# A change to a kernel

A Trainium2 kernel in raw Bass. Each change is traced through the code before it is run; then its result is given, and at the end why.

## The inputs

The reference program's inputs, by name, type and shape:

~~~text
x: float32 [16, 256, 512]
ctx_2048: float32 [16, 256, 512]
mask_BxS2_bf1: bool [16, 256]
L0_xattn_theta_w: float32 [128, 256]
L0_xattn_theta_b: float32 [128]
L0_xattn_phi_w: float32 [128, 256]
L0_xattn_phi_b: float32 [128]
L0_xattn_g_w: float32 [128, 256]
L0_xattn_g_b: float32 [128]
L0_xattn_w_w: float32 [256, 128]
L0_xattn_w_b: float32 [256]
L0_xattn_bn_gamma: float32 [256]
L0_xattn_bn_beta: float32 [256]
L0_xattn_bn_mean: float32 [256]
L0_xattn_bn_var: float32 [256]
L1_xattn_Wq: float32 [512, 512]
L1_xattn_Wk: float32 [512, 512]
L1_xattn_Wv: float32 [512, 512]
L1_xattn_Wo: float32 [512, 512]
L1_xattn_ln_gamma: float32 [512]
L1_xattn_ln_beta: float32 [512]
L1_xattn_gate: float32 [1]
~~~

## The kernel

This version passes the check below. Parts that the changes do not touch are left out, as marked.

~~~python
from contextlib import ExitStack
import concourse.bass as bass
from concourse import mybir
F32 = mybir.dt.float32
F32R = mybir.dt.float32r
U8 = mybir.dt.uint8
ALU = mybir.AluOpType
ACT = mybir.ActivationFunctionType
AX = mybir.AxisListType
P = 128
LN_EPS = 1e-5
BN_EPS = 1e-5
def two_layer_cross_attention(
    nc, x, ctx2, mask, wpgT, thT, ww, cols, pgb, wkT, wqT, wvT, woT, mask_bias, out,
):
    B, C, N = x.shape
    CI = thT.shape[1]
    H = 16
    DH = N // H
    KC = C // P
    KN = N // P
    G = H // 4
    RQ = 3 * DH
    R_MASK, R_M = RQ, RQ + 1
    R_ALL = RQ + 3
    SCALE = float(DH) ** -0.5
    assert C == 256 and N == 512 and CI == P and DH == 32
    V_THB, V_GAM, V_BET, V_MEAN, V_VAR, V_WB, V_LG, V_LB, V_GATE = 0, 1, 3, 5, 7, 9, 11, 15, 19
    NV = 20
    with ExitStack() as ctx:
        def sb(name, shape, dt=F32):
            return ctx.enter_context(nc.sbuf_tensor(name, shape, dt))
        def bank(name):
            return ctx.enter_context(nc.psum_tensor(name, [P, 512], F32))
        per = {}
        def sem(name, each_sample):
            s = ctx.enter_context(nc.semaphore(name))
            per[name] = each_sample
            return (s, name)
        def after(eng, s, sample, k):
            value = per[s[1]] * sample + k
            if isinstance(value, int) and value <= 0:
                return
            eng.wait_ge(s[0], value)
        def after_plain(eng, s, sample, k):
            if not isinstance(sample, int):
                eng.wait_ge(vec_in[0], 48)
            after(eng, s, sample, k)
        wpg = sb("wpg", [P, 2, KC, 2 * CI], F32R)
        thw = sb("thw", [P, 2, KC, CI], F32R)
# ... lines 51 to 55 left out
        vec = sb("vec", [P, NV])
# ... lines 57 to 76 left out
        ths = sb("ths", [P, 2, N], F32R)
        x1 = sb("x1", [P, KC, N])
        res = sb("res", [P, KC, N])
        a32 = sb("a32", [P, KN, C])
        kst = sb("kst", [P, H, C], F32R)
        qst = sb("qst", [P, H, C], F32R)
# ... lines 83 to 87 left out
        mx = sb("mx", [P, 2, H])
# ... lines 89 to 97 left out
        aT = cs[:, :, :].rearrange("p a (k t) -> p a k t", k=KN)
        xk = xs[:, :, :].rearrange("p a (k n) -> p a k n", k=KC)
        ck = cs[:, :, :].rearrange("p a (k n) -> p a k n", k=KC)
        gpv = gp[:, :].rearrange("p (m w a c) -> p m w a c", m=KN, w=2, a=2)
        qs = gp[:, :].rearrange("p (a g t) -> p a g t", a=2, g=G)
        ST = [bank("ST0"), bank("ST1")]
        PV = bank("PV")
        CB = [bank("C0"), bank("C1")]
        DB = [bank("D0"), bank("D1")]
        EB = bank("E")
        SB = DB + ST
        vec_in = sem("vec_in", 0)
        stage_in = [sem(f"stage_in{i}", 0) for i in range(6)]
        const_done = sem("const_done", 0)
        stack_set = sem("stack_set", 0)
        ident_set = sem("ident_set", 0)
        qst_set = sem("qst_set", 0)
# ... lines 115 to 126 left out
        wwT_done = sem("wwT_done", 0)
        bias_stored = sem("bias_stored", 0)
        HALF_IN = (2 * 5 + 1) * 16
# ... lines 130 to 139 left out
        pg32_done, pgH_done, pgL_done = sem("pg32_done", 2), sem("pgH_done", 2), sem("pgL_done", 2)
        thH_done, thL_done = sem("thH_done", 1), sem("thL_done", 1)
        a32_done, aH_done, aL_done = sem("a32_done", 4), sem("aH_done", 2), sem("aL_done", 2)
        m32_done, MH_done, ML_done = sem("m32_done", 2), sem("MH_done", 1), sem("ML_done", 1)
        AH_done, AL_done = sem("AH_done", 1), sem("AL_done", 1)
# ... lines 145 to 148 left out
        max_done, mH_done, mL_done = sem("max_done", H), sem("mH_done", 2), sem("mL_done", 2)
        pts_done = sem("pts_done", H)
        exp_done, rec_done, o32_done = sem("exp_done", H), sem("rec_done", G), sem("o32_done", G)
        oH_done, oL_done, out_done = sem("oH_done", 2), sem("oL_done", 2), sem("out_done", 2)
# ... lines 153 to 168 left out
        CUT = [sum(len(stage[m]) for m in range(n + 1)) for n in range(4)]
        big = [(wk, wkT), (wq, wqT), (wv, wvT), (wo, woT)]
        STN = [8 * (k // 8) + 2 * (k % 4) + (k % 8) // 4 for k in range(H)]
# ... lines 172 to 174 left out
            def load_c(s):
                after_plain(sp, aT_full, s, 0)
                sp.dma_start(cin[:, :, :], ctx2[s].rearrange("(k p) n -> p k n", p=P)).then_inc(c_in[0], 16)
            def load_x(s):
                after_plain(sp, x1_done, s, 0)
                after_plain(sp, xL_done, s, 0)
                sp.dma_start(xin[:, :, :], x[s].rearrange("(k p) n -> p k n", p=P)).then_inc(x_in[0], 16)
            def low_rows(s, half, dst, low, row, done):
                after_plain(sp, done, s, half + 1)
                d = dst[:, :, :].rearrange("p (f j g) t -> p f j g t", f=2, j=4)
                for j in range(4):
                    sp.dma_start(d[row:row + DH, half, j, :, :].bitcast(F32),
                                 low[DH * j:DH * j + DH, 2 * half:2 * half + 2, :].bitcast(F32)
                                 ).then_inc(half_in[half][0], 16)
            def high_again(s, half, dst, row, moved):
                after_plain(sp, moved[half], s, 4)
                sp.dma_start(dst[row:row + DH, 8 * half:8 * half + 8, :].bitcast(F32),
                             dst[0:DH, 8 * half:8 * half + 8, :].bitcast(F32)).then_inc(half_in[half][0], 16)
            def stack_k(s, half):
                after_plain(sp, ST_full, s, 8 * half - 8)
                if isinstance(s, int) and s == 0 and half == 0:
                    sp.wait_ge(bias_stored[0], 16)
                    sp.wait_ge(stack_set[0], 1)
                sp.dma_start(kst[R_MASK:R_MASK + 1, 8 * half:8 * half + 8, :].bitcast(F32),
                             mask_bias[s].rearrange("(o n) -> o n", o=1).unsqueeze(1).to_broadcast([1, 8, C])
                             ).then_inc(half_in[half][0], 16)
                low_rows(s, half, kst, ks[:, 1, :, :], 2 * DH, KL_done)
                high_again(s, half, kst, DH, k_moved)
            def stack_q(s, half):
                low_rows(s, half, qst, qs[:, 1, :, :], DH, QL_done)
                high_again(s, half, qst, 2 * DH, q_moved)
            def load_weight(n):
                for k0, k1, place in stage[n]:
                    sp.dma_start(place, big[n][1][k0 * P:k1 * P, :].rearrange("(k p) n -> p k n", p=P)
                                 ).then_inc(stage_in[n][0], 16)
# ... lines 210 to 225 left out
            def turn(cb, nb, pb):
                if pb is not None and cb is not None:
                    load_c(pb)
                if nb is not None:
                    stack_k(nb, 0)
                    if pb is not None:
                        load_x(pb)
                    stack_q(nb, 0)
                    stack_k(nb, 1)
                    stack_q(nb, 1)
                    for half in range(2):
                        for a, s in enumerate((mH_done, mL_done)):
                            after_plain(sp, s, nb, half + 1)
                            sp.dma_start(qst[R_M + a:R_M + a + 1, 8 * half:8 * half + 8, :].bitcast(F32),
                                         mrow[:, a, :].bitcast(F32)).then_inc(mrow_in[0], 16)
                if cb is not None:
                    after_plain(sp, out_done, cb, 2)
                    sp.dma_start(out[cb].rearrange("(k p) n -> p k n", p=P), res[:, :, :]).then_inc(stored[0], 16)
# ... lines 244 to 258 left out
            def make_rstd(s):
                after(pool, ve_done, s, 1)
                pool.tensor_tensor(rstd[:, :], var_eps[:, :], neg_half[:, :], ALU.pow).then_inc(rstd_done[0], 1)
                after(pool, rstd_done, s, 1)
                after(pool, nmean_done, s, 1)
                pool.tensor_tensor(nshift[:, :], nmean[:, :], rstd[:, :], ALU.mult).then_inc(shift_done[0], 1)
            def x_low(s):
                after(pool, xH_done, s, 1)
                pool.tensor_tensor(xs[:, 1, :], xin[:, :, :].rearrange("p k n -> p (k n)"),
                                   xs[:, 0, :].bitcast(F32), ALU.subtract).then_inc(xL_done[0], 1)
            def c_low(s):
                after(pool, cH_done, s, 1)
                pool.tensor_tensor(cs[:, 1, :], cin[:, :, :].rearrange("p k n -> p (k n)"),
                                   cs[:, 0, :].bitcast(F32), ALU.subtract).then_inc(cL_done[0], 1)
# ... lines 273 to 279 left out
            def phi_g_low(s):
                for i in range(2):
                    after(pool, pgH_done, s, i + 1)
                    src = pg32[:, 2 * i:2 * i + 2, :].rearrange("p m (w c) -> p m w c", w=2)
                    pool.tensor_tensor(gpv[:, 2 * i:2 * i + 2, :, 1, :], src,
                                       gpv[:, 2 * i:2 * i + 2, :, 0, :].bitcast(F32),
                                       ALU.subtract).then_inc(pgL_done[0], 1)
            def cut_low(n):
                pool.wait_ge(w_high[0], CUT[n])
                w = big[n][0]
                for k0, k1, place in stage[n]:
                    pool.tensor_tensor(w[:, 1, k0:k1, :], place, w[:, 0, k0:k1, :].bitcast(F32),
                                       ALU.subtract).then_inc(w_low[0], 1)
            phi_g_low(0)
            def turn(cb, nb, pb):
                def out_low(i):
                    after(pool, oH_done, cb, i + 1)
                    pool.tensor_tensor(os_[:, 1, 2 * i:2 * i + 2, :], o32[:, 2 * i:2 * i + 2, :],
                                       os_[:, 0, 2 * i:2 * i + 2, :].bitcast(F32),
                                       ALU.subtract).then_inc(oL_done[0], 1)
                if cb is None:
                    for n in range(1, 4):
                        cut_low(n)
                else:
                    for k in range(H if nb is not None else 0):
                        after(pool, exp_done, cb, k + 1)
                        if k % 4 == 0:
                            after(pool, PV_full, cb, k // 4)
                        pool.tensor_tensor(pts[:, k % 4, :], pt[:, k % 8, 0:C], pt[:, k % 8, C:2 * C],
                                           ALU.add).then_inc(pts_done[0], 1)
                        if k == 11:
                            out_low(0)
                    if nb is None:
                        out_low(0)
                    out_low(1)
                if pb is not None:
                    make_rstd(pb)
                    c_low(pb)
                    x_low(pb)
                    phi_g_low(pb)
# ... lines 320 to 326 left out
        def _(act):
            def x_high(s):
                after(act, x_in, s, 16)
                after(act, Q_full, s, 0)
                act.activation(xs[:, 0, :], xin[:, :, :].rearrange("p k n -> p (k n)"), ACT.Copy).then_inc(xH_done[0], 1)
            def c_high(s):
                after(act, c_in, s, 16)
                after(act, V_full, s, 0)
                act.activation(cs[:, 0, :], cin[:, :, :].rearrange("p k n -> p (k n)"), ACT.Copy).then_inc(cH_done[0], 1)
            def normalise(s):
                after(act, cH_done, s, 1)
                after(act, cL_done, s, 1)
                after(act, rstd_done, s, 1)
                after(act, shift_done, s, 1)
                for k in range(KC):
                    act.activation(cin[:, k, :], cin[:, k, :], ACT.Identity, bias=nshift[:, k:k + 1],
                                   scale=rstd[:, k:k + 1]).then_inc(xhat_done[0], 1)
            def theta_high(s):
                after(act, th_full, s, 1)
                act.activation(ths[:, 0, :], EB[:, :], ACT.Identity,
                               bias=vec[:, V_THB:V_THB + 1]).then_inc(thH_done[0], 1)
            def a_transposed_out(s, cb):
                after(act, aL_done, s, 0)
                if cb is not None:
                    after(act, oL_done, cb, 2)
                for d in range(KN):
                    if d % 2 == 0:
                        after(act, aT_full, s, d // 2 + 1)
                    act.activation(a32[:, d, :], DB[d // 2][:, (d % 2) * C:(d % 2) * C + C], ACT.Identity,
                                   bias=vec[:, V_LB + d:V_LB + d + 1],
                                   scale=vec[:, V_LG + d:V_LG + d + 1]).then_inc(a32_done[0], 1)
                    if d % 2:
                        after(act, a32_done, s, d + 1)
                        after(act, pg_full, s, 2)
                        act.activation(aT[:, 0, d - 1:d + 1, :], a32[:, d - 1:d + 1, :], ACT.Copy
                                       ).then_inc(aH_done[0], 1)
            def cut_high(n):
                act.wait_ge(stage_in[n][0], 16 * len(stage[n]))
                for k0, k1, place in stage[n]:
                    act.activation(big[n][0][:, 0, k0:k1, :], place, ACT.Copy).then_inc(w_high[0], 1)
            c_high(0)
            x_high(0)
            act.wait_ge(vec_in[0], 48)
            act.activation(gate_t[:, :], vec[:, V_GATE:V_GATE + 1], ACT.Tanh).then_inc(gate_done[0], 1)
            normalise(0)
            cut_high(0)
            a_transposed_out(0, None)
            def turn(cb, nb, pb):
                TB = ST if nb is not None else ST + DB
                def exp(k):
                    if cb is None:
                        return
                    if k % 4 == 0:
                        after(act, PV_full, cb, max(k // 4 - 1, 0))
                    if k == 0 and isinstance(cb, int) and cb == 0:
                        act.wait_ge(w_low[0], CUT[3] - 1)
                    after(act, ST_full, cb, k + 1)
                    act.activation(pt[:, k % 8, :], TB[k % len(TB)][:, :], ACT.Exp, scale=SCALE).then_inc(exp_done[0], 1)
                def keep_x1():
                    after(act, stored, cb, 0)
                    after(act, x1_done, cb, 2)
                    act.activation(res[:, :, :], x1[:, :, :], ACT.Copy).then_inc(res_done[0], 1)
                def high(full, bank_, dst, i, done, free, free_k):
                    after(act, free, nb, free_k)
                    after(act, full, nb, i + 1)
                    act.activation(dst[:, 0, 2 * i:2 * i + 2, :], bank_[:, :].rearrange("p (a t) -> p a t", a=2),
                                   ACT.Copy).then_inc(done[0], 1)
# ... lines 394 to 396 left out
                def move(dst, src, half, j, done, moved):
                    after(act, ST_full, nb, 8 * half - 8)
                    after(act, done, nb, half + 1)
                    n = 8 * half + 2 * j
                    act.activation(dst[0:DH, n:n + 2, :], src[DH * j:DH * j + DH, 0, 2 * half:2 * half + 2, :].bitcast(F32),
                                   ACT.Copy).then_inc(moved[half][0], 1)
                k_move = lambda half, j: move(kst, ks, half, j, KH_done, k_moved)
                q_move = lambda half, j: move(qst, qs, half, j, QH_done, q_moved)
                def values(i):
                    if cb is not None:
                        after(act, PV_full, cb, 4)
                    after(act, V_full, nb, i + 1)
                    act.activation(vt[:, i, :], CB[i][:, :], ACT.Copy).then_inc(V_done[0], 1)
                S1, S2 = nb is not None, cb is not None
                exp(0)
                if S1:
                    theta_high(nb)
                exp(1)
                if S1:
                    if cb is None:
                        cut_high(1)
                        cut_high(2)
                exp(2)
# ... lines 420 to 456 left out
                if S1:
                    values(1)
                if pb is not None:
                    x_high(pb)
                    normalise(pb)
                    a_transposed_out(pb, cb)
            turn(None, 0, 1)
            turn(0, 1, 2)
            with act.Fori(1, B - 2) as i:
                turn(i, i + 1, i + 2)
            turn(B - 2, B - 1, None)
            turn(B - 1, None, None)
        @block.vector
        def _(dve):
            def stats(s):
                after(dve, c_in, s, 16)
                for k in range(KC):
                    dve.bn_stats(st6[:, k, :], cin[:, k, :]).then_inc(st6_done[0], 1)
                after(dve, st6_done, s, KC)
                dve.tensor_tensor(mv[:, :, 0], st6[:, :, 1], st6[:, :, 4], ALU.add).then_inc(mv_done[0], 1)
                dve.tensor_tensor(mv[:, :, 1], st6[:, :, 1], st6[:, :, 4], ALU.subtract).then_inc(mv_done[0], 1)
                dve.tensor_tensor(ve[:, :], st6[:, :, 2], st6[:, :, 5], ALU.add).then_inc(mv_done[0], 1)
                after(dve, mv_done, s, 3)
                dve.tensor_scalar(nmean[:, :], mv[:, :, 0], -0.5, None, ALU.mult).then_inc(nmean_done[0], 1)
                dve.tensor_scalar(ve2[:, :], ve[:, :], 1.0 / N, LN_EPS, ALU.mult, ALU.add).then_inc(mv_done[0], 1)
                dve.scalar_tensor_tensor(out=dsq[:, :], in0=mv[:, :, 1], scalar=0.25, in1=mv[:, :, 1],
                                         op0=ALU.mult, op1=ALU.mult).then_inc(mv_done[0], 1)
                after(dve, mv_done, s, 5)
                dve.tensor_tensor(var_eps[:, :], ve2[:, :], dsq[:, :], ALU.add).then_inc(ve_done[0], 1)
            def theta_low(s):
                after(dve, thH_done, s, 1)
                dve.scalar_tensor_tensor(out=ths[:, 1, :], in0=EB[:, :], scalar=vec[:, V_THB:V_THB + 1],
                                         in1=ths[:, 0, :].bitcast(F32), op0=ALU.add,
                                         op1=ALU.subtract).then_inc(thL_done[0], 1)
            def phi_g_high(s, i):
                after(dve, pgL_done, s, 0)
                after(dve, pg_full, s, i + 1)
                dve.tensor_tensor(pg32[:, 2 * i:2 * i + 2, :], CB[i][:, :].rearrange("p (m n) -> p m n", m=2),
                                  bias_pg[:, :].unsqueeze(1).to_broadcast([P, 2, 2 * CI]), ALU.add
                                  ).then_inc(pg32_done[0], 1)
                after(dve, pg32_done, s, i + 1)
                dve.tensor_copy(gpv[:, 2 * i:2 * i + 2, :, 0, :],
                                pg32[:, 2 * i:2 * i + 2, :].rearrange("p m (w c) -> p m w c", w=2)
                                ).then_inc(pgH_done[0], 1)
            dve.memset(qst[RQ:P, :, :].bitcast(F32), 1.0).then_inc(qst_set[0], 1)
            stats(0)
            dve.wait_ge(stage_in[4][0], 16)
            dve.tensor_copy(wpg[:, 0, :, :], s_wpg).then_inc(small_high[0], 1)
            dve.wait_ge(small_high[0], 1)
            dve.tensor_tensor(wpg[:, 1, :, :], s_wpg, wpg[:, 0, :, :].bitcast(F32), ALU.subtract).then_inc(small_low[0], 1)
            after(dve, cH_done, 0, 1)
            dve.tensor_tensor(cs[:, 1, :], cin[:, :, :].rearrange("p k n -> p (k n)"),
                              cs[:, 0, :].bitcast(F32), ALU.subtract).then_inc(cL_done[0], 1)
            dve.wait_ge(vec_in[0], 48)
            dve.tensor_scalar(bn_scale[:, :], vec[:, V_VAR:V_VAR + KC], BN_EPS, None, ALU.add).then_inc(setup_bn[0], 1)
            dve.tensor_scalar(rec[0:B, :], mask8[:, :], 1.0, 3e38, ALU.subtract, ALU.mult).then_inc(mask_done[0], 1)
            dve.wait_ge(mask_done[0], 1)
            dve.tensor_scalar(mask_row[:, :], rec[0:B, :], 1e3, None, ALU.mult).then_inc(setup_v[0], 1)
            dve.wait_ge(stage_in[5][0], 32)
            dve.tensor_copy(thw[:, 0, :, :], s_th).then_inc(small_high[0], 1)
            dve.wait_ge(small_high[0], 2)
            dve.tensor_tensor(thw[:, 1, :, :], s_th, thw[:, 0, :, :].bitcast(F32), ALU.subtract).then_inc(small_low[0], 1)
            dve.wait_ge(setup_g[0], 1)
            dve.tensor_tensor(bn_scale[:, :], bn_tmp[:, :], vec[:, V_GAM:V_GAM + KC], ALU.mult).then_inc(setup_bn[0], 1)
            dve.tensor_tensor(bn_shift[:, :], vec[:, V_WB:V_WB + KC], vec[:, V_MEAN:V_MEAN + KC],
                              ALU.subtract).then_inc(setup_bn[0], 1)
            dve.wait_ge(setup_bn[0], 3)
            dve.tensor_tensor(bn_tmp[:, :], bn_shift[:, :], bn_scale[:, :], ALU.mult).then_inc(setup_bn[0], 1)
# ... lines 525 to 527 left out
            dve.wait_ge(setup_bn[0], 4)
            dve.tensor_tensor(bn_shift[:, :], bn_tmp[:, :], vec[:, V_BET:V_BET + KC], ALU.add).then_inc(setup_bn[0], 1)
            dve.wait_ge(wwT_full[0], 1)
            dve.tensor_copy(wwT[:, 0, :], EB[:, 0:C]).then_inc(wwT_done[0], 1)
            dve.wait_ge(wwT_done[0], 1)
            dve.tensor_tensor(wwT[:, 1, :], EB[:, 0:C], wwT[:, 0, :].bitcast(F32), ALU.subtract).then_inc(wwT_done[0], 1)
            phi_g_high(0, 0)
            phi_g_high(0, 1)
            dve.wait_ge(w_high[0], 1)
            dve.tensor_tensor(wk[:, 1, :, :], stage[0][0][2], wk[:, 0, :, :].bitcast(F32), ALU.subtract).then_inc(wk_low[0], 1)
            dve.wait_ge(gate_done[0], 1)
            def turn(cb, nb, pb):
                def low(done_h, bank_, dst, hi, i, s, done):
                    after(dve, done_h, s, i + 1)
                    dve.tensor_tensor(dst, bank_[:, :].rearrange("p (a t) -> p a t", a=2), hi.bitcast(F32),
                                      ALU.subtract).then_inc(done[0], 1)
                AB = [PV] if nb is not None else [PV, EB]
                def attended(g):
                    if cb is None:
                        return
                    if g == 0:
                        if nb is not None:
                            after(dve, aL_done, nb, 2)
                        after(dve, oL_done, cb, 0)
                    after(dve, PV_full, cb, g + 1)
                    if len(AB) > 1:
                        after(dve, o32_done, cb, g)
                    src = AB[g % len(AB)]
                    dve.reciprocal(rec[:, :], src[:, C:2 * C]).then_inc(rec_done[0], 1)
                    after(dve, rec_done, cb, g + 1)
                    dve.tensor_tensor(o32[:, g, :], src[:, 0:C], rec[:, :], ALU.mult).then_inc(o32_done[0], 1)
                    if g % 2:
                        i = g // 2
                        after(dve, O_full, cb, 0)
                        after(dve, o32_done, cb, g + 1)
                        dve.tensor_copy(os_[:, 0, g - 1:g + 1, :], o32[:, g - 1:g + 1, :]).then_inc(oH_done[0], 1)
                if nb is not None:
                    for i in range(2):
                        after(dve, aH_done, nb, i + 1)
                        dve.tensor_tensor(aT[:, 1, 2 * i:2 * i + 2, :], a32[:, 2 * i:2 * i + 2, :],
                                          aT[:, 0, 2 * i:2 * i + 2, :].bitcast(F32), ALU.subtract).then_inc(aL_done[0], 1)
                    theta_low(nb)
                    after(dve, M_full, nb, 1)
                    dve.tensor_scalar(m32[:, 0, :], PV[:, 0:P], 1.0 / N, None, ALU.mult).then_inc(m32_done[0], 1)
                    after(dve, m32_done, nb, 1)
                    dve.scalar_tensor_tensor(out=m32[:, 1, :], in0=PV[:, P:2 * P], scalar=1.0 / N, in1=m32[:, 0, :],
                                             op0=ALU.mult, op1=ALU.add).then_inc(m32_done[0], 1)
                    after(dve, m32_done, nb, 2)
                    dve.tensor_copy(ms[:, 0, :], m32[:, 1, :]).then_inc(MH_done[0], 1)
                    after(dve, MH_done, nb, 1)
                    dve.tensor_tensor(ms[:, 1, :], m32[:, 1, :], ms[:, 0, :].bitcast(F32),
                                      ALU.subtract).then_inc(ML_done[0], 1)
                    after(dve, A_full, nb, 1)
                    dve.tensor_copy(as_[:, 0, :], EB[:, 0:C]).then_inc(AH_done[0], 1)
                    after(dve, AH_done, nb, 1)
                    dve.tensor_tensor(as_[:, 1, :], EB[:, 0:C], as_[:, 0, :].bitcast(F32),
                                      ALU.subtract).then_inc(AL_done[0], 1)
                k_low = lambda i: low(KH_done, DB[i], ks[:, 1, 2 * i:2 * i + 2, :], ks[:, 0, 2 * i:2 * i + 2, :],
                                      i, nb, KL_done)
# ... lines 587 to 590 left out
                def sum_x1():
                    if cb is not None:
                        after(dve, res_done, cb, 1)
                    for i in range(KC):
                        after(dve, wy_full, nb, i + 1)
                        dve.scalar_tensor_tensor(out=x1[:, i, :], in0=CB[i][:, :], scalar=bn_shift[:, i:i + 1],
                                                 in1=xin[:, i, :], op0=ALU.add, op1=ALU.add).then_inc(x1_done[0], 1)
                def maximum(n):
                    after(dve, pre_full, nb, n + 1)
                    dve.tensor_reduce(mx[:, :, n], SB[n % 4][:, :].rearrange("p (a s) -> p a s", a=2),
                                      AX.X, ALU.max).then_inc(max_done[0], 1)
                def maxima_rows(half):
                    after(dve, mT_full, nb, half + 1)
                    after(dve, mrow_in, nb, 32 * half)
                    dve.tensor_copy(mrow[:, 0, :], PV[0:H // 2, 0:C]).then_inc(mH_done[0], 1)
                    after(dve, mH_done, nb, half + 1)
                    dve.tensor_tensor(mrow[:, 1, :], PV[0:H // 2, 0:C], mrow[:, 0, :].bitcast(F32),
                                      ALU.subtract).then_inc(mL_done[0], 1)
                OB = [EB, EB] if nb is not None else CB
                def final(i):
                    after(dve, O_full, cb, i + 1)
                    if nb is not None:
                        after(dve, res_done, cb, 1)
                    else:
                        after(dve, stored, cb, 0)
                    dve.scalar_tensor_tensor(out=res[:, i, :], in0=OB[i][:, :], scalar=gate_t[:, 0:1],
                                             in1=(x1 if nb is None else res)[:, i, :], op0=ALU.mult, op1=ALU.add).then_inc(out_done[0], 1)
                S1, S2 = nb is not None, cb is not None
                if S1:
# ... lines 620 to 634 left out
                    attended(2)
                if S1:
                    q_low(1)
                if S2:
                    attended(3)
                if S1:
                    for n in range(9):
                        maximum(n)
                    maximum(9)
                    maxima_rows(0)
                    for n in range(10, 14):
                        maximum(n)
                if S2:
                    final(0)
                if pb is not None:
                    phi_g_high(pb, 0)
                if S1:
                    maximum(14)
                    maximum(15)
                if S2:
                    final(1)
                if S1:
                    maxima_rows(1)
                if pb is not None:
                    phi_g_high(pb, 1)
            turn(None, 0, 1)
            turn(0, 1, 2)
            with dve.Fori(1, B - 2) as i:
                turn(i, i + 1, i + 2)
            turn(B - 2, B - 1, None)
            turn(B - 1, None, None)
        @block.tensor
        def _(pe):
            PASSES = ((0, 0), (0, 1), (1, 0))
            def product(dst, depth, left, right, only=None):
                jobs = [(k, a, b) for k in range(depth) for a, b in PASSES]
                last = None
                for n, (k, a, b) in enumerate(jobs):
                    if only is None or n in only:
                        last = pe.matmul(dst, left(a, k), right(b, k), start=(n == 0), stop=(n == len(jobs) - 1))
                return last
            def a_transposed(s_, nb):
                after(pe, xhat_done, s_, 2)
                for d in range(KN):
                    if d % 2 == 0 and nb is not None:
                        after(pe, max_done, nb, 13 + d // 2)
                    for s in range(KC):
                        last = pe.transpose(DB[d // 2][:, (d % 2) * C + s * P:(d % 2) * C + (s + 1) * P],
                                            cin[:, s, d * P:(d + 1) * P], ident[:, :])
                    if d % 2:
                        last.then_inc(aT_full[0], 1)
            def phi_g(s, i, nb):
                after(pe, cH_done, s, 1)
                after(pe, cL_done, s, 1)
                if nb is not None:
                    after(pe, V_done, nb, i + 1)
                for m in (2 * i, 2 * i + 1):
                    last = product(CB[i][:, (m % 2) * 256:(m % 2) * 256 + 256], KC,
                                   lambda a, k: ck[:, a, k, m * P:(m + 1) * P], lambda b, k: wpg[:, b, k, :])
                last.then_inc(pg_full[0], 1)
            def theta(s, cb):
                after(pe, xH_done, s, 1)
                after(pe, xL_done, s, 1)
                if cb is not None:
                    after(pe, out_done, cb, 2)
                else:
                    after(pe, AL_done, s, 0)
                product(EB[:, :], KC, lambda a, k: thw[:, a, k, :], lambda b, k: xk[:, b, k, :]
                        ).then_inc(th_full[0], 1)
            pe.wait_ge(small_low[0], 1)
            phi_g(0, 0, None)
            phi_g(0, 1, None)
            pe.wait_ge(const_done[0], 3)
            pe.wait_ge(ww_scaled[0], 2)
            for k in range(KC):
                last = pe.transpose(EB[:, k * P:(k + 1) * P], s_ww[:, k, :], ident[:, :])
            last.then_inc(wwT_full[0], 1)
            a_transposed(0, None)
            pe.wait_ge(small_low[0], 2)
            pe.wait_ge(wwT_done[0], 2)
            theta(0, None)
            def turn(cb, nb, pb):
                def m_product():
                    after(pe, pgL_done, nb, 2)
                    if cb is not None:
                        after(pe, mL_done, cb, 2)
                    for m in range(KN):
                        for a in range(2):
                            last = pe.matmul(PV[:, 0:2 * P], gpv[:, m, 1, a, :],
                                             gpv[:, m, 0, :, :].rearrange("p a c -> p (a c)"),
                                             start=(m == 0 and a == 0), stop=(m == KN - 1 and a == 1))
                    last.then_inc(M_full[0], 1)
                def a_product():
                    after(pe, ML_done, nb, 1)
                    after(pe, thL_done, nb, 1)
                    product(EB[:, 0:C], 1, lambda a, k: ms[:, a, :], lambda b, k: wwT[:, b, :]).then_inc(A_full[0], 1)
                def w_y():
                    after(pe, AL_done, nb, 1)
                    for i in range(KC):
                        product(CB[i][:, :], 1, lambda a, k: as_[:, a, i * P:(i + 1) * P],
                                lambda b, k: ths[:, b, :]).then_inc(wy_full[0], 1)
                def x1_transposed():
                    after(pe, x1_done, nb, 2)
                    for d in range(KN):
                        for s in range(KC):
                            last = pe.transpose(CB[d // 2][:, (d % 2) * C + s * P:(d % 2) * C + (s + 1) * P],
                                                x1[:, s, d * P:(d + 1) * P], ident[:, :])
                        if d % 2:
                            last.then_inc(x1T_full[0], 1)
                def k_tile(g):
                    if g == 0:
                        pe.wait_ge(wk_low[0], 1) if isinstance(nb, int) and nb == 0 else None
                        after(pe, aL_done, nb, 2)
                    last = product(DB[g // 2][:, (g % 2) * C:(g % 2) * C + C], KN,
                                   lambda a, k: wk[:, a, k, g * P:(g + 1) * P], lambda b, k: aT[:, b, k, :])
                    if g % 2:
                        last.then_inc(K_full[0], 1)
                def q_tile(g):
                    if g == 0:
                        pe.wait_ge(w_low[0], CUT[1] - 1) if isinstance(nb, int) and nb == 0 else None
                        after(pe, x1TL_done, nb, 2)
                    if g % 2 == 0:
                        after(pe, KL_done, nb, g // 2 + 1)
                    last = product(DB[g // 2][:, (g % 2) * C:(g % 2) * C + C], KN,
                                   lambda a, k: wq[:, a, k, g * P:(g + 1) * P], lambda b, k: x1T[:, b, k, :])
                    if g % 2:
                        last.then_inc(Q_full[0], 1)
                def scores(n):
                    if n == 0:
                        if isinstance(nb, int) and nb == 0:
                            pe.wait_ge(qst_set[0], 1)
                    if n % 8 == 0:
                        after(pe, half_in[n // 8], nb, HALF_IN)
                    if n < 2:
                        after(pe, QL_done, nb, n + 1)
                    elif n >= 4:
                        after(pe, max_done, nb, n - 3)
                    elif cb is not None:
                        after(pe, exp_done, cb, 13 + n)
                    for t in range(2):
                        last = pe.matmul(SB[n % 4][:, t * C:(t + 1) * C], qst[0:R_MASK + 1, n, t * P:(t + 1) * P],
                                         kst[0:R_MASK + 1, n, :], start=True, stop=True)
                    last.then_inc(pre_full[0], 1)
                def maxima_transposed(half):
                    after(pe, max_done, nb, 8 * half + 8)
                    if half == 1:
                        after(pe, mL_done, nb, 1)
                    elif cb is not None:
                        after(pe, o32_done, cb, G)
                    else:
                        after(pe, m32_done, nb, 2)
                    for t in range(2):
                        last = pe.transpose(PV[0:H // 2, t * P:(t + 1) * P], mx[:, t, 8 * half:8 * half + 8], ident[:, :])
                    last.then_inc(mT_full[0], 1)
                TB = ST if nb is not None else ST + DB
                AB = [PV] if nb is not None else [PV, EB]
                def scores_t(k):
# ... lines 792 to 800 left out
                    for s in range(2):
                        last = pe.matmul(TB[k % len(TB)][:, s * C:(s + 1) * C], kst[0:R_ALL, n, s * P:(s + 1) * P],
                                         qst[0:R_ALL, n, :], start=True, stop=True)
                    last.then_inc(ST_full[0], 1)
                def attend(g):
                    if cb is None:
                        return
                    if g == 0:
                        after(pe, V_done, cb, 2)
                        after(pe, mL_done, cb, 2)
                        if nb is not None:
                            after(pe, m32_done, nb, 2)
                    after(pe, exp_done, cb, 4 * g + 4)
                    if g >= len(AB):
                        after(pe, o32_done, cb, g - len(AB) + 1)
                    elif g == 1:
                        after(pe, out_done, cb, 0)
                    dst = AB[g % len(AB)]
                    for s in range(2):
                        for j in range(4):
                            h = 4 * g + j
                            pe.matmul(dst[DH * j:DH * j + DH, 0:C], vt[:, s, DH * h:DH * h + DH],
                                      pt[:, (g % 2) * 4 + j, s * C:(s + 1) * C], start=(s == 0), stop=(s == 1))
                    if nb is None:
                        for s in range(2):
                            for j in range(4):
                                last = pe.matmul(dst[DH * j:DH * j + DH, C:2 * C], ones[:, :],
                                                 pt[:, (g % 2) * 4 + j, s * C:(s + 1) * C], start=(s == 0), stop=(s == 1))
                    else:
                        after(pe, pts_done, cb, 4 * g + 4)
                        for j in range(4):
                            last = pe.matmul(dst[DH * j:DH * j + DH, C:2 * C], ones[:, :], pts[:, j, :],
                                             start=True, stop=True)
                    last.then_inc(PV_full[0], 1)
                def v_matmuls(lo, hi):
                    for q in range(lo, hi):
                        i, w = divmod(q, 12)
                        last = product(CB[i][:, :], KN, lambda a, k: aT[:, a, k, i * P:(i + 1) * P],
                                       lambda b, k: wv[:, b, k, :], only=(w,))
                        if w == 11:
                            last.then_inc(V_full[0], 1)
                def o_matmuls(lo, hi):
                    for q in range(lo, hi):
                        i, w = divmod(q, 12)
                        if w == 0:
                            if isinstance(cb, int) and cb == 0:
                                pe.wait_ge(w_low[0], CUT[3] - 1)
                            if nb is not None and i == 0:
                                after(pe, AL_done, nb, 1)
                            elif nb is not None:
                                after(pe, out_done, cb, 1)
                        if w % 6 == 0:
                            after(pe, oL_done, cb, w // 6 + 1)
                        last = product((CB[i] if nb is None else EB)[:, :], KN, lambda a, k: os_[:, a, k, i * P:(i + 1) * P],
                                       lambda b, k: wo[:, b, k, :], only=(w,))
                        if w == 11:
                            last.then_inc(O_full[0], 1)
                S1, S2 = nb is not None, cb is not None
                beside = {k: [] for k in range(-1, H)}
# ... lines 860 to 878 left out
                if S1:
                    pe.wait_ge(w_low[0], CUT[2] - 1) if isinstance(nb, int) and nb == 0 else None
                    v_matmuls(0, 3 if S2 else 24)
                if S2:
                    attend(G - 1)
                V_AT = {0: (3, 6), 1: (6, 10), 2: (10, 13), 3: (13, 17), 4: (17, 19), 5: (19, 21), 6: (21, 24)}
                O_AT = {n: (2 * n - 14, 2 * n - 12) for n in range(7, 13)} | {14: (12, 14), 15: (14, 16)}
                for n in range(H):
                    if S1:
                        scores(n)
                        if S2 and n in V_AT:
                            v_matmuls(*V_AT[n])
                        if n == 9:
                            maxima_transposed(0)
                    if S1 and S2 and n in O_AT:
                        o_matmuls(*O_AT[n])
                    if pb is not None and n == 13:
                        phi_g(pb, 0, nb)
                if S1 and S2:
                    o_matmuls(16, 24)
                if S1:
                    maxima_transposed(1)
                if not S1:
                    for part in range(2):
                        for i in range(2):
                            o_matmuls(12 * i + 6 * part, 12 * i + 6 * part + 6)
                if pb is not None:
                    phi_g(pb, 1, nb)
                    a_transposed(pb, nb)
                    theta(pb, cb)
            turn(None, 0, 1)
            turn(0, 1, 2)
            with pe.Fori(1, B - 2) as i:
                turn(i, i + 1, i + 2)
            turn(B - 2, B - 1, None)
            turn(B - 1, None, None)
def kernel(**inputs):
# ... lines 916 to 919 left out
    def by_partition(name):
        return a[name].reshape(-1, 128).T
# ... lines 922 to 941 left out
    args = [nc.dram_tensor(k, v.shape, mybir.dt.from_np(v.dtype), kind="ExternalInput").ap()
            for k, v in arrays.items()]
    B, C, N = a["x"].shape
    args.append(nc.dram_tensor("mask_bias", (B, C), F32, kind="Internal").ap())
    args.append(nc.dram_tensor("out", (B, C, N), F32, kind="ExternalOutput").ap())
# ... lines 947 to 950 left out
~~~

## The check

Each version is built for the chip and then run in the instruction-level simulator with its race detector on. The run must end, and the outputs must be finite and agree with the reference within bounds. A version can fail by a data race, a semaphore race, a deadlock, NaN or inf, wrong values, a read of memory that it has not written, or a refusal by the build. The simulator fills memory that was never written with NaN and refuses most reads of bytes that still belong to an earlier tile.

## Change 1, to the kernel above

~~~diff
--- before.py
+++ after.py
@@ -105,7 +105,7 @@
         CB = [bank("C0"), bank("C1")]
         DB = [bank("D0"), bank("D1")]
         EB = bank("E")
-        SB = DB + ST
+        SB = [(DB + ST)[n % 4] if n < 10 else ST[n % 2] for n in range(H)]
         vec_in = sem("vec_in", 0)
         stage_in = [sem(f"stage_in{i}", 0) for i in range(6)]
         const_done = sem("const_done", 0)
@@ -343,7 +343,7 @@
                                    scale=rstd[:, k:k + 1]).then_inc(xhat_done[0], 1)
             def theta_high(s):
                 after(act, th_full, s, 1)
-                act.activation(ths[:, 0, :], EB[:, :], ACT.Identity,
+                act.activation(ths[:, 0, :], CB[0][:, :], ACT.Identity,
                                bias=vec[:, V_THB:V_THB + 1]).then_inc(thH_done[0], 1)
             def a_transposed_out(s, cb):
                 after(act, aL_done, s, 0)
@@ -371,6 +371,7 @@
             normalise(0)
             cut_high(0)
             a_transposed_out(0, None)
+            theta_high(0)
             def turn(cb, nb, pb):
                 TB = ST if nb is not None else ST + DB
                 def exp(k):
@@ -409,8 +410,6 @@
                     act.activation(vt[:, i, :], CB[i][:, :], ACT.Copy).then_inc(V_done[0], 1)
                 S1, S2 = nb is not None, cb is not None
                 exp(0)
-                if S1:
-                    theta_high(nb)
                 exp(1)
                 if S1:
                     if cb is None:
@@ -460,6 +459,7 @@
                     x_high(pb)
                     normalise(pb)
                     a_transposed_out(pb, cb)
+                    theta_high(pb)
             turn(None, 0, 1)
             turn(0, 1, 2)
             with act.Fori(1, B - 2) as i:
@@ -485,7 +485,7 @@
                 dve.tensor_tensor(var_eps[:, :], ve2[:, :], dsq[:, :], ALU.add).then_inc(ve_done[0], 1)
             def theta_low(s):
                 after(dve, thH_done, s, 1)
-                dve.scalar_tensor_tensor(out=ths[:, 1, :], in0=EB[:, :], scalar=vec[:, V_THB:V_THB + 1],
+                dve.scalar_tensor_tensor(out=ths[:, 1, :], in0=CB[0][:, :], scalar=vec[:, V_THB:V_THB + 1],
                                          in1=ths[:, 0, :].bitcast(F32), op0=ALU.add,
                                          op1=ALU.subtract).then_inc(thL_done[0], 1)
             def phi_g_high(s, i):
@@ -498,6 +498,11 @@
                 dve.tensor_copy(gpv[:, 2 * i:2 * i + 2, :, 0, :],
                                 pg32[:, 2 * i:2 * i + 2, :].rearrange("p m (w c) -> p m w c", w=2)
                                 ).then_inc(pgH_done[0], 1)
+            def a_low(s):
+                for i in range(2):
+                    after(dve, aH_done, s, i + 1)
+                    dve.tensor_tensor(aT[:, 1, 2 * i:2 * i + 2, :], a32[:, 2 * i:2 * i + 2, :],
+                                      aT[:, 0, 2 * i:2 * i + 2, :].bitcast(F32), ALU.subtract).then_inc(aL_done[0], 1)
             dve.memset(qst[RQ:P, :, :].bitcast(F32), 1.0).then_inc(qst_set[0], 1)
             stats(0)
             dve.wait_ge(stage_in[4][0], 16)
@@ -535,6 +540,8 @@
             phi_g_high(0, 1)
             dve.wait_ge(w_high[0], 1)
             dve.tensor_tensor(wk[:, 1, :, :], stage[0][0][2], wk[:, 0, :, :].bitcast(F32), ALU.subtract).then_inc(wk_low[0], 1)
+            a_low(0)
+            theta_low(0)
             dve.wait_ge(gate_done[0], 1)
             def turn(cb, nb, pb):
                 def low(done_h, bank_, dst, hi, i, s, done):
@@ -562,11 +569,6 @@
                         after(dve, o32_done, cb, g + 1)
                         dve.tensor_copy(os_[:, 0, g - 1:g + 1, :], o32[:, g - 1:g + 1, :]).then_inc(oH_done[0], 1)
                 if nb is not None:
-                    for i in range(2):
-                        after(dve, aH_done, nb, i + 1)
-                        dve.tensor_tensor(aT[:, 1, 2 * i:2 * i + 2, :], a32[:, 2 * i:2 * i + 2, :],
-                                          aT[:, 0, 2 * i:2 * i + 2, :].bitcast(F32), ALU.subtract).then_inc(aL_done[0], 1)
-                    theta_low(nb)
                     after(dve, M_full, nb, 1)
                     dve.tensor_scalar(m32[:, 0, :], PV[:, 0:P], 1.0 / N, None, ALU.mult).then_inc(m32_done[0], 1)
                     after(dve, m32_done, nb, 1)
@@ -597,7 +599,7 @@
                                                  in1=xin[:, i, :], op0=ALU.add, op1=ALU.add).then_inc(x1_done[0], 1)
                 def maximum(n):
                     after(dve, pre_full, nb, n + 1)
-                    dve.tensor_reduce(mx[:, :, n], SB[n % 4][:, :].rearrange("p (a s) -> p a s", a=2),
+                    dve.tensor_reduce(mx[:, :, n], SB[n][:, :].rearrange("p (a s) -> p a s", a=2),
                                       AX.X, ALU.max).then_inc(max_done[0], 1)
                 def maxima_rows(half):
                     after(dve, mT_full, nb, half + 1)
@@ -638,25 +640,32 @@
                 if S2:
                     attended(3)
                 if S1:
-                    for n in range(9):
-                        maximum(n)
-                    maximum(9)
-                    maxima_rows(0)
-                    for n in range(10, 14):
+                    for n in range(10):
                         maximum(n)
                 if S2:
                     final(0)
+                if S1:
+                    maximum(10)
+                    maxima_rows(0)
+                    maximum(11)
+                    maximum(12)
                 if pb is not None:
                     phi_g_high(pb, 0)
                 if S1:
+                    maximum(13)
+                if pb is not None:
+                    phi_g_high(pb, 1)
+                if S1:
                     maximum(14)
                     maximum(15)
+                if pb is not None:
+                    a_low(pb)
+                if S1:
+                    maxima_rows(1)
+                if pb is not None:
+                    theta_low(pb)
                 if S2:
                     final(1)
-                if S1:
-                    maxima_rows(1)
-                if pb is not None:
-                    phi_g_high(pb, 1)
             turn(None, 0, 1)
             turn(0, 1, 2)
             with dve.Fori(1, B - 2) as i:
@@ -677,7 +686,7 @@
                 after(pe, xhat_done, s_, 2)
                 for d in range(KN):
                     if d % 2 == 0 and nb is not None:
-                        after(pe, max_done, nb, 13 + d // 2)
+                        after(pe, max_done, nb, 9 + d // 2)
                     for s in range(KC):
                         last = pe.transpose(DB[d // 2][:, (d % 2) * C + s * P:(d % 2) * C + (s + 1) * P],
                                             cin[:, s, d * P:(d + 1) * P], ident[:, :])
@@ -692,14 +701,11 @@
                     last = product(CB[i][:, (m % 2) * 256:(m % 2) * 256 + 256], KC,
                                    lambda a, k: ck[:, a, k, m * P:(m + 1) * P], lambda b, k: wpg[:, b, k, :])
                 last.then_inc(pg_full[0], 1)
-            def theta(s, cb):
+            def theta(s):
                 after(pe, xH_done, s, 1)
                 after(pe, xL_done, s, 1)
-                if cb is not None:
-                    after(pe, out_done, cb, 2)
-                else:
-                    after(pe, AL_done, s, 0)
-                product(EB[:, :], KC, lambda a, k: thw[:, a, k, :], lambda b, k: xk[:, b, k, :]
+                after(pe, pg32_done, s, 1)
+                product(CB[0][:, :], KC, lambda a, k: thw[:, a, k, :], lambda b, k: xk[:, b, k, :]
                         ).then_inc(th_full[0], 1)
             pe.wait_ge(small_low[0], 1)
             phi_g(0, 0, None)
@@ -711,8 +717,7 @@
             last.then_inc(wwT_full[0], 1)
             a_transposed(0, None)
             pe.wait_ge(small_low[0], 2)
-            pe.wait_ge(wwT_done[0], 2)
-            theta(0, None)
+            theta(0)
             def turn(cb, nb, pb):
                 def m_product():
                     after(pe, pgL_done, nb, 2)
@@ -726,10 +731,14 @@
                     last.then_inc(M_full[0], 1)
                 def a_product():
                     after(pe, ML_done, nb, 1)
-                    after(pe, thL_done, nb, 1)
+                    if cb is not None:
+                        after(pe, out_done, cb, 2)
+                    else:
+                        pe.wait_ge(wwT_done[0], 2)
                     product(EB[:, 0:C], 1, lambda a, k: ms[:, a, :], lambda b, k: wwT[:, b, :]).then_inc(A_full[0], 1)
                 def w_y():
                     after(pe, AL_done, nb, 1)
+                    after(pe, thL_done, nb, 1)
                     for i in range(KC):
                         product(CB[i][:, :], 1, lambda a, k: as_[:, a, i * P:(i + 1) * P],
                                 lambda b, k: ths[:, b, :]).then_inc(wy_full[0], 1)
@@ -768,11 +777,11 @@
                     if n < 2:
                         after(pe, QL_done, nb, n + 1)
                     elif n >= 4:
-                        after(pe, max_done, nb, n - 3)
+                        after(pe, max_done, nb, n - 3 if n < 12 else n - 1)
                     elif cb is not None:
                         after(pe, exp_done, cb, 13 + n)
                     for t in range(2):
-                        last = pe.matmul(SB[n % 4][:, t * C:(t + 1) * C], qst[0:R_MASK + 1, n, t * P:(t + 1) * P],
+                        last = pe.matmul(SB[n][:, t * C:(t + 1) * C], qst[0:R_MASK + 1, n, t * P:(t + 1) * P],
                                          kst[0:R_MASK + 1, n, :], start=True, stop=True)
                     last.then_inc(pre_full[0], 1)
                 def maxima_transposed(half):
@@ -882,30 +891,33 @@
                 if S2:
                     attend(G - 1)
                 V_AT = {0: (3, 6), 1: (6, 10), 2: (10, 13), 3: (13, 17), 4: (17, 19), 5: (19, 21), 6: (21, 24)}
-                O_AT = {n: (2 * n - 14, 2 * n - 12) for n in range(7, 13)} | {14: (12, 14), 15: (14, 16)}
+                O_AT = {n: (3 * n - 21, 3 * n - 18) for n in range(7, 11)}
                 for n in range(H):
                     if S1:
                         scores(n)
                         if S2 and n in V_AT:
                             v_matmuls(*V_AT[n])
-                        if n == 9:
+                        if n == 10:
                             maxima_transposed(0)
                     if S1 and S2 and n in O_AT:
                         o_matmuls(*O_AT[n])
-                    if pb is not None and n == 13:
-                        phi_g(pb, 0, nb)
+                    if pb is not None:
+                        if n in (11, 12):
+                            phi_g(pb, n - 11, nb)
+                        if n == 13:
+                            a_transposed(pb, nb)
+                        if n == 14:
+                            theta(pb)
                 if S1 and S2:
-                    o_matmuls(16, 24)
+                    o_matmuls(12, 18)
                 if S1:
                     maxima_transposed(1)
+                if S1 and S2:
+                    o_matmuls(18, 24)
                 if not S1:
                     for part in range(2):
                         for i in range(2):
                             o_matmuls(12 * i + 6 * part, 12 * i + 6 * part + 6)
-                if pb is not None:
-                    phi_g(pb, 1, nb)
-                    a_transposed(pb, nb)
-                    theta(pb, cb)
             turn(None, 0, 1)
             turn(0, 1, 2)
             with pe.Fori(1, B - 2) as i:
~~~

### Trace

1. The hunks, in the diff's order.
- `SB` becomes a 16-entry list over D0, D1, ST0, ST1.
- `theta_high` reads `CB[0]` instead of `EB`. It is issued in the ACT set-up and at the end of the ACT turn, no longer after `exp(0)`.
- `theta_low` reads `CB[0]`. `a_low` is a new function, and both run in the DVE set-up and at the end of the DVE turn.
- `maximum` indexes `SB[n]`. The DVE tail is reordered: maxima, `final(0)`, rows, `phi_g_high`, `a_low`, `theta_low`, `final(1)`.
- `a_transposed` waits `max_done` 9 + d//2 instead of 13 + d//2.
- `theta(s)` writes `CB[0]` after `pg32_done` 1. Its `out_done`/`AL_done` waits and the `wwT_done` wait before it are removed.
- `a_product` drops `thL_done` and gains `out_done, cb, 2` or `wwT_done` 2. `w_y` gains `thL_done`.
- `scores` waits n - 3 below 12 and n - 1 from 12, and writes `SB[n]`.
- `O_AT` is n = 7..10, three matmuls each. `phi_g`, `a_transposed` and `theta` move into the PE loop at n = 11..14, and the O tail is split around `maxima_transposed(1)`.

2. Scores banks. The entries are 0..9 = D0 D1 ST0 ST1 D0 D1 ST0 ST1 D0 D1 and 10..15 = ST0 ST1 ST0 ST1 ST0 ST1. Is each reuse covered?
- n=4 (D0, last used by 0) waits 1.
- n=10 (ST0, last used by 6) waits 7, which is exactly maximum 6.
- n=11 (ST1, last 7) waits 8.
- n=12 (last 10) waits 11, n=13 (last 11) waits 12, n=14 waits 13 and n=15 waits 14.

Every wait reaches the earlier reader. n=2 and n=3 wait `exp_done` 15 and 16, the last exps on ST0 and ST1, as before.

3. `a_transposed(pb, nb)` at n=13. D0 was last used by n=8 and D1 by n=9. Waits 9 and 10 count maxima 0..8 and 0..9, so both banks have been read. Scores 14 and 15 use only ST. The next D writer, `k_tile`, waits `aL_done` 2, which follows `aH_done` and so the ACT reads of D.

4. `theta` in C0. `phi_g(pb, 0)` fills C0, `phi_g_high` reads it and increments `pg32_done`, and `theta` does `after(pe, pg32_done, s, 1)`. The tensor_copy that follows reads `pg32`, not the bank. ACT reads C0 after `th_full`, and DVE reads it after `thH_done`, so the two reads do not meet in one bank. The next printed writer, `w_y`, has `after(pe, thL_done, nb, 1)`.

5. `ths` is now overwritten for pb in the same turn in which `w_y(nb)` reads it. `theta_high` waits `th_full`, incremented by a matmul issued after `w_y`. The Trainium skill's TensorE page states that matmuls complete in program order, so the old reads are over.

6. `aT` is a view of `cs`, which `phi_g(pb)` reads. ACT writes `aT[:, 0]` only after `pg_full` 2, and `a_low` waits `aH_done`. K and V of nb have read `aT` before `c_high(pb)`, which waits `V_full, s, 0`. `a32` is rewritten only after `oL_done` cb 2. All of this holds with the early `a_low`.

7. `gp` holds both `gpv` and `qs`. Does the earlier `phi_g_high(pb, 0)` overwrite `qs` while a DMA still reads it? It follows `maximum(12)`. Scores 8 and later wait `half_in[1]` at `HALF_IN`, so the stacking of half 1 has landed.

8. Set-up and turn(None, 0, 1).
- `theta(0)` needs `pg32_done` 1 from `phi_g_high(0, 0)`. That follows `wwT_full`, which PE gives before `a_transposed(0)`.
- `a_low(0)` needs `aH_done`, and so `aT_full` and `pg_full`, both issued by then.
- `a_product` takes its else branch, `wwT_done` 2, which protects EB and `wwT`.
- In the loop, scores(12) needs maximum 10. Here `final(0)` is absent, so DVE reaches it.
- maximum 11 follows `maxima_rows(0)`, fed by the transpose at n=10, and scores(13) waits for that maximum.

The printed lines close this turn. Part of the ACT order and the `beside` table are left out.

9. The new EB wait, in turn(0, 1, 2): cb=0, nb=1. `a_product` runs `after(pe, out_done, cb, 2)`. `per["out_done"]` is 2, so PE waits for 2·0 + 2 = 2. Who increments `out_done`? Only `final(0)` and `final(1)` do. turn(None, 0, 1) runs neither, because both are under `if S2`. The count on entry is therefore 0, and both increments must come from this same turn.

10. Can they arrive? `final(0)` does `after(dve, O_full, cb, i + 1)`, so it needs `O_full` ≥ 1. That increment is on the w=11 matmul of `o_matmuls` on PE. At w=0, i=0, with nb present, `o_matmuls` runs `after(pe, AL_done, nb, 1)`, a wait for 1·1 + 1 = 2. The count is 1 after sample 0. The second `AL_done` increment comes from DVE after `after(dve, A_full, nb, 1)`, and `A_full` for sample 1 is incremented by the final matmul of this very `a_product`.

11. The cycle is therefore `a_product(1)` → `out_done` 2 → `final` → `O_full` 1 → `o_matmuls` → `AL_done` 2 → `A_full` 2 → `a_product(1)`. Does it depend on the omitted lines that place `a_product`? No. If `a_product` is issued before `o_matmuls`, PE stops on `out_done`. If it were issued after, PE would stop on `AL_done`. Both are waits on the one PE stream, and each needs what the other gives.

12. Is the sample index perhaps one behind, so that cb means an already finished sample? The SP turn stores `out[cb]` after `out_done, cb, 2` in the same turn, and `o_matmuls` on PE and `final` on DVE both use this turn's cb. The removed wait in `theta(pb, cb)` had the same value, but it stood at the end of the PE turn, after `o_matmuls(16, 24)`. Moved to `a_product(nb)`, which belongs before the O product, the same number refers to outputs not yet begun.

13. Remaining places. `final(0)` before maximum 10 needs O matmuls 0..11, issued by n=10, while scores(12) is the first to need maximum 10; that order would be sound. `o_matmuls(12, 18)` waits `out_done` 1 for EB, given by `final(0)`. `final(1)` comes last on DVE and needs matmul 23, issued after `maxima_transposed(1)`, with no further cycle.

14. Weighing. No unordered access was found in the set-up or the first turn, which come before the fault. The cycle of step 11 is certain on every schedule and is met in the second turn, before any output is stored. The forecast is that PE stops on `out_done` in turn(0, 1, 2), the other engines run dry behind it, and the version fails as a deadlock.

Verdict before the run: it deadlocks (chance of passing: 3 in 100).

### Result

The version deadlocked.

~~~text
DeadlockException: Deadlock detected!
simulate(): machine quiescent with 49 timeline(s) still parked — deadlock:
  core 0 I-117: parked on SemWait { wait: SyncWait { sync_type: semaphore, id: 147, ant_name: Some("ST_full"), wait_mode: sem_ge_imm, wait_value: Some(8), wait_reg: None }, receive_overhead_ns: 0 }
  core 0 I-1365: parked on SemWait { wait: SyncWait { sync_type: semaphore, id: 139, ant_name: Some("A_full"), wait_mode: sem_ge_imm, wait_value: Some(2), wait_reg: None }, receive_overhead_ns: 7 }
  core 0 I-2193: parked on SemWait { wait: SyncWait { sync_type: semaphore, id: 180, ant_name: Some("out_done"), wait_mode: sem_ge_imm, wait_value: Some(2), wait_reg: None }, receive_overhead_ns: 29 }
[cut]
~~~

## Trying a fix

Steps 9 to 11 found it: I-2193 is `a_product(1)` waiting `out_done` 2, and I-1365 is the DVE wait for `A_full` 2. EB needs only the outputs before cb finished, so the offset must be 0. The message is cut.

~~~diff
--- before.py
+++ after.py
@@ -733,5 +733,5 @@
                     after(pe, ML_done, nb, 1)
                     if cb is not None:
-                        after(pe, out_done, cb, 2)
+                        after(pe, out_done, cb, 0)
                     else:
                         pe.wait_ge(wwT_done[0], 2)
~~~

At cb=0 no wait is emitted, and `w_y(0)` has already waited for `AL_done` on EB. Later turns wait 2·cb, which the previous turn's two finals supply. The reordered tail with `theta`, `a_low` and `final(1)` has never run in a turn with all three samples, so a hidden fault there or in the left-out lines is the remaining risk. The printed waits show no second cycle, so a pass is likely. Chance of passing: 87 in 100.

The patched version passed the check.

The run confirms that the deadlock is gone and that no hidden fault fails the check; the patched version was not run on a chip. The patch cures the fault: `a_product` keeps a wait for the earlier finals that read EB, and the early `theta`, `a_low` and reordered tail stay. It gives up no part of the change, and the printed code shows no other place to mend.

## Why change 1 failed

The deciding rule is from the code: an in-order stream cannot pass a wait whose increments depend on its own later instructions. In the base kernel `theta(pb, cb)` carried the same wait safely, because it stood at the end of the turn, after the O product. A chip would hang too, since the Trainium skill's page on debugging hangs lists unsatisfiable semaphore waits; not run.

The trace in hindsight. The forecast was right, and steps 9 to 11 decided it. Recounted: `HALF_IN` is 11 DMAs (6 for k, 5 for q), and scores 10 to 15 wait 7, 8, 11, 12, 13, 14. Step 12 says `a_product(nb)` "belongs before the O product"; its call is in left-out lines, but the `AL_done` wait in `o_matmuls` and the base kernel's pass imply that place. Step 11 did not need it, and the message supports it. Step 8 says that the printed lines close the first turn, which is too strong, since it names left-out lines on which that rests; the patched version's pass settles that the turn closes. The trace named no second fault, and that pass supports the reordered maxima, banks and `theta` of steps 2 to 7 and 13 together, without testing any of them alone.

To carry over. When a wait for a bank's last reader moves from the end of a pipelined turn to the start of the next, recompute its sample index. Then follow the awaited increment back, to see that it does not depend on instructions the waiting engine issues later.
